# A change to a kernel

A Trainium2 kernel in raw Bass. Each change is traced through the code before it is run; then its result is given, and at the end why.

## The inputs

From the reference program:

~~~python
kernel_name = 'mk_xattn_seq_d2_seqx_r8_a2e3fc'
~~~

The reference program's inputs, by name, type and shape:

~~~text
x: float32 [4, 256, 256]
ctx_2048: float32 [4, 64, 256]
mask_Bx1xSxS2_ff0: float32 [4, 1, 256, 64]
L0_xattn_Wq: float32 [256, 256]
L0_xattn_bq: float32 [256]
L0_xattn_Wk: float32 [256, 64]
L0_xattn_bk: float32 [64]
L0_xattn_Wv: float32 [256, 64]
L0_xattn_bv: float32 [64]
L0_xattn_Wo: float32 [256, 256]
L0_xattn_bo: float32 [256]
L0_xattn_gamma: float32 [256]
L0_xattn_beta: float32 [256]
L1_xattn_ln1_scale: float32 [256]
L1_xattn_ln1_offset: float32 [256]
L1_xattn_wq1: float32 [256, 2048]
L1_xattn_bq1: float32 [2048]
L1_xattn_wk1: float32 [256, 2048]
L1_xattn_bk1: float32 [2048]
L1_xattn_wv1: float32 [256, 2048]
L1_xattn_bv1: float32 [2048]
L1_xattn_wo1: float32 [2048, 256]
L1_xattn_bo1: float32 [256]
L1_xattn_bias_k1: float32 [1, 1, 16, 128]
L1_xattn_bias_v1: float32 [1, 1, 16, 128]
L1_xattn_ln2_scale: float32 [256]
L1_xattn_ln2_offset: float32 [256]
L1_xattn_wq2: float32 [256, 2048]
L1_xattn_bq2: float32 [2048]
L1_xattn_wk2: float32 [256, 2048]
L1_xattn_bk2: float32 [2048]
L1_xattn_wv2: float32 [256, 2048]
L1_xattn_bv2: float32 [2048]
L1_xattn_wo2: float32 [2048, 256]
L1_xattn_bo2: float32 [256]
L1_xattn_bias_k2: float32 [1, 1, 16, 128]
L1_xattn_bias_v2: float32 [1, 1, 16, 128]
L1_xattn_ln_mlp_scale: float32 [256]
L1_xattn_ln_mlp_offset: float32 [256]
L1_xattn_w_fc1: float32 [256, 1024]
L1_xattn_b_fc1: float32 [1024]
L1_xattn_w_fc2: float32 [1024, 256]
L1_xattn_b_fc2: float32 [256]
~~~

## The kernel

This version passes the check below. Parts that the changes do not touch are left out, as marked.

~~~python
from contextlib import ExitStack
import concourse.bass as bass
from concourse import mybir
F32, F32R = mybir.dt.float32, mybir.dt.float32r
ALU = mybir.AluOpType
ACT = mybir.ActivationFunctionType
AX_X = mybir.AxisListType.X
P = 128
B, S, S2, D = 4, 256, 64, 256
DC = D // P
TILES = B * S // P
NH, KVH, HD = 32, 8, 8
# ... lines 13 to 18 left out
CT = 32
LAYERS, H, K = 2, 16, 128
HP = H // 2
KEYS = S2 + 1
CK = B * S2
SLOTS = 4
# ... lines 25 to 29 left out
W_N = W_COL + 4
# ... lines 31 to 36 left out
SCALE0, SCALE1 = HD ** -0.5, K ** -0.5
N_FILLS = 8
WARM_UPS = 12
def some(n):
    return not (isinstance(n, int) and n <= 0)
def ln_of1(n):
    return TILES + n - 2
BATCHES = ((0, 2), (0, HALF), (HALF, HALF))
BATCH_END = (2, 2 + HALF, 2 + 2 * HALF)
def build(nc, x_tok, xT_d, ctxT_d, mask_d, w0_d, cols0_d, rows_d, heads_d, bo_d, ln_d, fc1_d, bfc1_d, fc2_d,
          blockmask_d, ident_d, out_d):
    with ExitStack() as ctx:
# ... lines 49 to 52 left out
        def over(name, shape, where, skip=0, dtype=F32R):
            return nc.alloc_sbuf_tensor_at(name, shape, dtype, offset=place[where] + 4 * skip)
# ... lines 55 to 62 left out
        X = sb("X", [P, TILES, D])
# ... lines 64 to 101 left out
        AC = sb("AC", [P, DC + 1, B, H, S2])
        VW = sb("VW", [P, B, HP, D])
        bo_rows = sb("bo_rows", [P, LAYERS, D])
        bias_acc = sb("bias_acc", [P, D])
        ln_all = sb("ln_all", [P, (LAYERS + 1) * 4])
        xn = [sb(f"xn{i}", [P, D]) for i in range(2)] + [over("xn2", [P, D], "oT0", 0, F32), over("xn3", [P, D], "y0", 0, F32)]
# ... lines 108 to 115 stand in the diff
        sm = sb("sm", [P, H])
        rs = sb("rs", [P, H])
        pT = pT0[:, 0:HP, :]
        fc1 = sb("fc1", [P, DC, F])
        bfc1 = sb("bfc1", [P, FC])
        fc2 = over("fc2", [P, FC, D], "kT0", 0, F32)
# ... lines 122 to 128 left out
        s_banks = pb("s_banks", [P, 4, 512])
        bank4 = pb("bank4", [P, 512])
        bank5 = pb("bank5", [P, 512])
        bank6 = pb("bank6", [P, 512])
        bank7 = pb("bank7", [P, 512])
# ... lines 134 to 137 left out
        o0_ps = bank7[:, :]
        oT0_ps = bank7[:, 0:D]
        wo0_ps = bank7[:, D:2 * D]
        v0_ps = bank5[:, 0:B * KVH * HD]
        first_q0_ps = [s_banks[:, 3, 0:S], bank7[:, 0:S]]
        first_hT_ps = [s_banks[:, 3, i * D:(i + 1) * D] for i in range(2)]
# ... lines 144 to 150 stand in the diff
            return kT_bank[layer][:, w % 2 * CK:w % 2 * CK + CK]
        def vT_ps(layer, w):
            return vT_bank[layer][:, w % 2 * CK:w % 2 * CK + CK]
        def ac_ps(layer, w):
# ... lines 155 to 159 left out
        sx_ps = s_banks[:, 0:2, :]
# ... lines 161 to 166 left out
        ident_in, bv_in, ln_in = (sem(n) for n in ("ident_in", "bv_in", "ln_in"))
# ... lines 168 to 176 left out
        s0_mm, sc0_done, mx0_done, sub0_done, exp0_done = (
            sem(n) for n in ("s0_mm", "sc0_done", "mx0_done", "sub0_done", "exp0_done"))
# ... lines 179 to 182 left out
        w_in = [sem(f"w_in{w}") for w in range(SLOTS)]
# ... lines 184 to 189 left out
        kT_mm, kT_out, vT_mm, vT_out, ac_mm, ac_out, bqk_mm, bqk_out = (
            sem(n) for n in ("kT_mm", "kT_out", "vT_mm", "vT_out", "ac_mm", "ac_out", "bqk_mm", "bqk_out"))
# ... lines 192 to 195 left out
        hT_mm, hT_out, s_mm, sx_done, mx_done, sub_done, exp_done, sm_done, rs_done, pm_done = (
            sem(n) for n in ("hT_mm", "hT_out", "s_mm", "sx_done", "mx_done", "sub_done", "exp_done", "sm_done",
                             "rs_done", "pm_done"))
        half_mm, half_sx, half_mx, half_sub, half_exp, half_sm, half_rs, half_pm = (
            sem(n) for n in ("half_mm", "half_sx", "half_mx", "half_sub", "half_exp", "half_sm", "half_rs", "half_pm"))
        pT_mm, pT_out, o_mm, x_done = (sem(n) for n in ("pT_mm", "pT_out", "o_mm", "x_done"))
# ... lines 202 to 252 left out
        def _(pool):
# ... lines 254 to 384 left out
            for half in range(TILES // HALF):
# ... lines 386 to 391 left out
                pool.wait_ge(m_done, BATCH_END[half + 1])
# ... lines 393 to 395 left out
        def _(act):
# ... lines 397 to 407 left out
            def q_out(b):
# ... lines 409 to 411 left out
                for c in range(DC):
                    nc.scalar.activation(qT0[:, c], q0_ps[c], ACT.Identity, bias=bq_s[:, c:c + 1],
                                         scale=SCALE0).then_inc(q0_out, 1)
            def exp0(i, p, c):
                act.wait_ge(sub0_done, DC * i + c + 1)
                x = sc0[p][:, c * RT * HT * S2:(c + 1) * RT * HT * S2]
                nc.scalar.activation(x, x, ACT.Exp).then_inc(exp0_done, 1)
# ... lines 419 to 424 left out
            def vo0_copy(i):
                act.wait_ge(pv0_mm, i + 1)
                nc.scalar.copy(vo0[:], vo0_ps.rearrange("p (j t) -> p j t", j=4)).then_inc(vo0_out, 1)
            def oT0_copy(i):
                act.wait_ge(oT0_mm, i + 1)
                nc.scalar.copy(oT0[:], oT0_ps.rearrange("p (c t) -> p c t", c=DC)).then_inc(oT0_out, 1)
            def kT_copies(h, w, layer=0):
                act.wait_ge(kT_mm, h + 2)
                for j in range(2):
                    nc.scalar.activation(kT[:, w + j], kT_ps(layer, w + j), ACT.Identity,
                                         bias=kv_cols[:, C_K, bass.ds(h + j, 1)]).then_inc(kT_out, 1)
            def vT_copies(h, w, layer=0):
                act.wait_ge(vT_mm, h + 2)
                for j in range(2):
                    nc.scalar.activation(vT[:, w + j], vT_ps(layer, w + j), ACT.Identity,
                                         bias=kv_cols[:, C_V, bass.ds(h + j, 1)]).then_inc(vT_out, 1)
            def ac_copy(h, hh, w, layer=0):
                act.wait_ge(ac_mm, h + 1)
                nc.scalar.copy(AC[:, 0:DC, :, hh, :].rearrange("p c b a t -> p c b (a t)"),
                               ac_ps(layer, w).rearrange("p c (b t) -> p c b t", b=B)).then_inc(ac_out, 1)
            def bqk_copy(k, hh, layer=0):
# ... lines 446 to 451 stand in the diff
                nc.scalar.copy(VW[rows_to, 1::2, hp, :].rearrange("p b a d -> p b (a d)"), vw_ps(layer, w)[S2:P])\
                    .then_inc(vw_odd_out, 1)
            def hT_out_of(ps, n, p, layer):
                at = 4 * layer
                for c in range(DC):
                    nc.scalar.activation(hT[p][:, c], ps[:, c * P:(c + 1) * P], ACT.Identity,
                                         bias=ln_all[:, at + DC + c:at + DC + c + 1],
                                         scale=ln_all[:, at + c:at + c + 1]).then_inc(hT_out, 1)
            def tile0(b, p, first=False, last=False):
                i = 2 * b + p
                w1, w2 = 2 * p, 2 * p + 1
                h1, h2 = SLOTS * b + w1, SLOTS * b + w2
                hp = bass.ds(i, 1)
                next_tile = not (last and p == 1)
                if not (first and p == 0):
                    kT_copies(h1, w1)
                pT0_copy(i, 0)
                vT_copies(h1, w1)
# ... lines 470 to 479 stand in the diff
                if p == 0 and not last:
                    q_out(b + 1)
# ... lines 482 to 494 stand in the diff
                act.wait_ge(q0_mm, c + 1)
                nc.scalar.activation(qT0[:, c], first_q0_ps[c], ACT.Identity, bias=bq_s[:, c:c + 1], scale=SCALE0)\
                    .then_inc(q0_out, 1)
            kT_copies(0, 0)
# ... lines 499 to 508 left out
            def hT_copies(n, p, layer):
                act.wait_ge(hT_mm, n + 1)
                act.wait_ge(s_mm, n - 1)
                hT_out_of(hT_ps, n, p, layer)
            def exp1(n):
                act.wait_ge(sub_done, n + 1)
                nc.scalar.activation(px[:], px[:], ACT.Exp, scale=SCALE1).then_inc(exp_done, 1)
            def pT_copies(n):
                for g in range(2):
                    act.wait_ge(pT_mm, 2 * n + g + 1)
# ... lines 519 to 522 left out
            def hTm_copies(i):
                act.wait_ge(hTm_mm, i + 2)
                at = 4 * LAYERS
                for t in range(i, i + 2):
                    if t >= 2:
                        act.wait_ge(hTm_lo, t - 1)
                    for c in range(DC):
                        nc.scalar.activation(hTm[t % 2][:, c], hTm_ps[t][:, c * P:(c + 1) * P],
                                             ACT.Identity, bias=ln_all[:, at + DC + c:at + DC + c + 1],
                                             scale=ln_all[:, at + c:at + c + 1]).then_inc(hTm_out, 1)
# ... lines 533 to 538 left out
            def attention(layer):
                def pair(n, first=False, last=False):
                    for p in range(2):
                        if last and p == 1 and layer + 1 < LAYERS:
# ... lines 543 to 550 stand in the diff
                            exp1(n + p)
                        if last and p == 0 and layer + 1 == LAYERS:
                            hTm_copies(0)
                        pT_copies(n + p)
                        if not last:
                            hT_copies(n + p + 2, p, layer)
                            if first and layer + 1 == LAYERS:
                                fc_high(2 * p)
                                fc_high(2 * p + 1)
                        elif layer + 1 < LAYERS:
                            hT_copies(n + p + 2, p, layer + 1)
                        elif p == 0:
                            hTm_copies(2)
                n0 = layer * TILES
                if layer == 0:
                    oT0_copy(TILES - 1)
                pair(n0, first=True)
                with act.Fori(1, B - 1) as b:
                    pair(b * 2 + n0)
                pair(n0 + TILES - 2, last=True)
            attention(0)
            def pair1(k, at, w, last=False):
# ... lines 573 to 593 stand in the diff
                    k = half * FC + f
                    act.wait_ge(g_mm, k + 1)
                    if k >= GELUS:
# ... lines 597 to 602 left out
        def _(dve):
            dve.wait_ge(w0_in, 16)
            for c in range(DC):
                nc.vector.tensor_copy(
                    wk_rep[:, c].rearrange("p (k g d) -> p k g d", k=KVH, g=G),
                    w0[:, c, D:D + KVH * HD].rearrange("p (k d) -> p k d", k=KVH).unsqueeze(2)
                    .to_broadcast([P, KVH, G, HD])).then_inc(wkrep_done, 1)
# ... lines 610 to 613 left out
            for c in range(DC):
                dve.wait_ge(kT0_out, c + 1)
                nc.vector.tensor_tensor(
                    kblk[:, c], kT0[:, c, 0:S2].unsqueeze(1).to_broadcast([P, HT, S2]),
                    head_of_row[:, :].unsqueeze(2).to_broadcast([P, HT, S2]), ALU.mult).then_inc(kblk_done, 1)
            def tile_of(i):
                return X[:, bass.ds(i, 1), :].rearrange("p a d -> p (a d)")
            def ln_moments(x, n):
                if some(n):
                    dve.wait_ge(ln_done, n)
                nc.vector.bn_stats(stats[:], x).then_inc(ln_stats, 1)
                dve.wait_ge(ln_stats, n + 1)
                nc.vector.tensor_copy(carrier[:], stats[:, 0:1])
                nc.vector.bn_aggr(mv[:], stats[:]).then_inc(ln_mv, 1)
            def ln_normal(out, x, n):
                dve.wait_ge(ln_rstd, n + 1)
                nc.vector.tensor_scalar(out, x, mv[:, 0:1], rstd[:], ALU.subtract, ALU.mult).then_inc(ln_done, 1)
            def batch_moments(k):
                first, n = BATCHES[k]
                done = BATCH_END[k] - n
                if k:
                    dve.wait_ge(m_mv, done)
                for j in range(n):
                    nc.vector.bn_stats(stats4[:, j, :], tile_of(first + j)).then_inc(m_stats, 1)
                if k:
                    dve.wait_ge(m_done, done)
                for j in range(n):
                    dve.wait_ge(m_stats, done + j + 1)
                    nc.vector.bn_aggr(mv4[:, j, :], stats4[:, j, :]).then_inc(m_mv, 1)
            def batch_normal(k):
                first, n = BATCHES[k]
                dve.wait_ge(m_rstd, k + 1)
                for j in range(n):
                    if k == 1:
                        dve.wait_ge(hT_mm, LAYERS * TILES)
                    elif k == 2:
                        dve.wait_ge(hTm_mm, j + 1)
                    nc.vector.tensor_scalar(xn[j][:], tile_of(first + j), mv4[:, j, 0:1], rstd4[:, j:j + 1],
                                            ALU.subtract, ALU.mult).then_inc(m_done, 1)
# ... lines 653 to 657 left out
            def masked0(i, p, c):
# ... lines 659 to 661 left out
                nc.vector.tensor_tensor(half0(p, c), s0_ps.rearrange("p r (g t) -> p (r g) t", t=S2),
                                        mask[:, bass.ds(i, 1), :].to_broadcast([P, RT * HT, S2]), ALU.add)\
                    .then_inc(sc0_done, 1)
            def max0(i, p, c):
                dve.wait_ge(sc0_done, DC * i + c + 1)
                nc.vector.tensor_reduce(max_of0(c), half0(p, c), AX_X, ALU.max).then_inc(mx0_done, 1)
            def sub0(i, p, c):
                dve.wait_ge(mx0_done, DC * i + c + 1)
                nc.vector.tensor_tensor(half0(p, c), half0(p, c), max_of0(c).unsqueeze(2)
                                        .to_broadcast([P, RT * HT, S2]), ALU.subtract).then_inc(sub0_done, 1)
            def out0(i, p):
                dve.wait_ge(o0_mm, i + 1)
                o = o0_ps.rearrange("p (j e) -> p j e", e=CT)
                nc.vector.reciprocal(rden0[:].rearrange("p (j a) -> p j a", a=2), o[:, :, 2 * HD:2 * VO])\
                    .then_inc(rden0_done, 1)
                dve.wait_ge(rden0_done, i + 1)
                nc.vector.tensor_tensor(
                    o0[p][:].rearrange("p (j a d) -> p j a d", a=2, d=HD),
                    o[:, :, 0:2 * HD].rearrange("p j (a d) -> p j a d", a=2),
                    rden0[:].rearrange("p (j a) -> p j a", a=2).unsqueeze(3).to_broadcast([P, NH // 2, 2, HD]), ALU.mult)\
                    .then_inc(o0_done, 1)
            def residual0(i):
                dve.wait_ge(wo0_mm, i + 1)
                if some(i):
                    dve.wait_ge(ln_done, i)
                dve.wait_ge(xbo_done, i + 1)
                nc.vector.tensor_tensor(y0[:], wo0_ps, tile_of(i), ALU.add).then_inc(y0_done, 1)
                dve.wait_ge(y0_done, i + 1)
                ln_moments(y0[:], i)
            def normal0(i):
                if some(i):
                    dve.wait_ge(z1_done, i)
                ln_normal(z0[:], y0[:], i)
            def bias_v_add(h, w, layer):
                dve.wait_ge(w_in[w], (h - w) * 4 + 16)
                column = bias_v_at(h, layer)
                if isinstance(h, int) and h % H == 0:
                    if layer:
                        dve.wait_ge(out_bias_mm, layer)
                    nc.vector.tensor_scalar(bias_acc[:], ring[w][:, W_O:], column, None, ALU.mult)                        .then_inc(bias_added, 1)
                else:
                    dve.wait_ge(bias_added, h)
                    nc.vector.scalar_tensor_tensor(bias_acc[:], ring[w][:, W_O:], column, bias_acc[:],
                                                   ALU.mult, ALU.add).then_inc(bias_added, 1)
            def out_bias_of(layer):
                dve.wait_ge(out_bias_mm, layer + 1)
                dve.wait_ge(bo_in, 32)
                nc.vector.tensor_tensor(bo_rows[:, layer, :], bo_rows[:, layer, :], out_bias_ps, ALU.add)\
                    .then_inc(out_bias_done, 1)
            def vw_even(h, hp, w, layer=0):
                dve.wait_ge(vw_mm, h + 1)
# ... lines 713 to 718 stand in the diff
                h1, h2 = SLOTS * b + w1, SLOTS * b + w2
                hp = bass.ds(i, 1)
                next_tile = not (last and p == 1)
                if not next_tile:
                    dve.wait_ge(x1_done, 2)
                    batch_moments(0)
                if not (first and p == 0):
                    out0(i - 1, 1 - p)
                if next_tile:
                    masked0(i + 1, 1 - p, 0)
                if not (first and p == 0):
                    residual0(i - 1)
                if next_tile:
                    max0(i + 1, 1 - p, 0)
# ... lines 733 to 751 stand in the diff
            v_ps = v0_ps.rearrange("p (b k d) -> p b k d", b=B, k=KVH)
            bv = rows[:, 4 * D:].rearrange("p (k d) -> p k d", k=KVH).unsqueeze(1).to_broadcast([P, B, KVH, HD])
            for half in range(2):
                part = slice(S2 * half, S2 * half + S2)
                nc.vector.tensor_tensor(vblk[part, :, :, HD * half:HD * half + HD], v_ps[part], bv[part], ALU.add)\
# ... lines 757 to 770 left out
            def scores_out(n, b):
                dve.wait_ge(s_mm, n + 1)
                nc.vector.tensor_tensor(
                    sx[:, :, 0:S2], sx_ps.rearrange("p r (j t) -> p (r j) t", t=S2),
                    AC[:, DC, bass.ds(b, 1)].rearrange("p a h t -> p (a h) t"), ALU.add).then_inc(sx_done, 1)
                dve.wait_ge(sx_done, n + 1)
                nc.vector.tensor_reduce(mx[:], sx[:], AX_X, ALU.max).then_inc(mx_done, 1)
# ... lines 778 to 780 left out
            def sums(n):
                dve.wait_ge(exp_done, n + 1)
                nc.vector.tensor_reduce(sm[:], px[:], AX_X, ALU.add).then_inc(sm_done, 1)
                dve.wait_ge(sm_done, n + 1)
                nc.vector.reciprocal(rs[:], sm[:]).then_inc(rs_done, 1)
            def weights(n):
                dve.wait_ge(rs_done, n + 1)
                if some(n):
# ... lines 789 to 843 stand in the diff
                nc.vector.tensor_tensor(tile_of(i), tile_of(i), o_ps, ALU.add).then_inc(x_done, 1)
            def attention(layer):
                n0 = layer * TILES
                heads = layer * H + H
                def pair(b, first=False, last=False):
                    for p in range(2):
# ... lines 850 to 852 left out
                        ahead = p if last else i + 2
                        if first and p == 0:
                            first_tile(layer)
                            dve.wait_ge(hT_mm, n + 1)
# ... lines 857 to 868 left out
                        if last and p == 1 and not mlp:
                            dve.wait_ge(rs_done, n + 1)
                            dve.wait_ge(pT_mm, 2 * n)
# ... lines 872 to 874 left out
                        if not mlp:
                            dve.wait_ge(hT_mm, n + 1)
# ... lines 877 to 888 left out
            def pair1(k, at, w):
                h, hp = 2 * k, bass.ds(at, 1)
                for j in range(2):
                    bias_v_add(h + j, w + j, 1)
                    vw_even(h + j, hp, w + j, 1)
# ... lines 894 to 902 stand in the diff
                dve.wait_ge(g_out, k + 1)
                if k == FC:
                    dve.wait_ge(y_mm, HALF)
                nc.vector.tensor_copy(gTh[:, f], gelu[:, k % GELUS]).then_inc(g_hi, 1)
                dve.wait_ge(g_hi, k + 1)
                nc.vector.tensor_tensor(gTl[:, f], gelu[:, k % GELUS], gTh[:, f].bitcast(F32), ALU.subtract)\
                    .then_inc(g_lo, 1)
            def y_out(i):
                dve.wait_ge(xb2_done, i + 1)
                dve.wait_ge(y_mm, i + 1)
                nc.vector.tensor_tensor(tile_of(i), tile_of(i), y_ps[i % len(y_ps)], ALU.add).then_inc(y_done, 1)
# ... lines 914 to 916 left out
            dve.wait_ge(x_done, LAYERS * TILES)
# ... lines 918 to 929 left out
        def _(pe):
            def mm(out, lhsT, rhs, k=0, n=1, **kw):
                return nc.tensor.matmul(out, lhsT, rhs, start=(k == 0), stop=(k == n - 1), **kw)
# ... lines 933 to 947 left out
            def q0(b, i=None):
# ... lines 949 to 952 left out
                else:
                    pe.wait_ge(xt_in, 16)
                    if some(i):
                        pe.wait_ge(bqk_out, i)
# ... lines 957 to 1010 left out
            def turn_o0(i, p):
                pe.wait_ge(o0_done, i + 1)
                for c in range(DC):
                    last = nc.tensor.transpose(oT0_ps[:, c * P:(c + 1) * P], o0[p][:, c * P:(c + 1) * P], ident[:])
                last.then_inc(oT0_mm, 1)
            def wo0(i):
                pe.wait_ge(oT0_out, i + 1)
                for c in range(DC):
                    last = mm(wo0_ps, oT0[:, c], w0[:, c, D + 2 * KVH * HD:], c, DC, skip_group_check=True)
                last.then_inc(wo0_mm, 1)
            def keys(h, w, layer=0):
                pe.wait_ge(w_in[w], (h - w) * 4 + 16)
                if some(h):
                    pe.wait_ge(kT_out, h - w % 2)
                for c in range(DC):
                    last = mm(kT_ps(layer, w), ring[w][:, W_K + c * K:W_K + (c + 1) * K], ctxT[:, c], c, DC,
                              skip_group_check=True)
                last.then_inc(kT_mm, 1)
            def vals(h, w, layer=0):
                if some(h):
                    pe.wait_ge(vT_out, h - w % 2)
                for c in range(DC):
                    last = mm(vT_ps(layer, w), ring[w][:, W_V + c * K:W_V + (c + 1) * K], ctxT[:, c], c, DC,
                              skip_group_check=True)
                last.then_inc(vT_mm, 1)
            def ac(h, w, layer=0):
                pe.wait_ge(kT_out, h + 1)
                if layer == 1:
                    pe.wait_ge(ac_out, h - 1)
                elif some(h):
                    pe.wait_ge(vw_even_out, h)
                    pe.wait_ge(vw_odd_out, h)
                for j in range(DC):
                    last = mm(ac_ps(layer, w)[:, j], ring[w][:, W_QT + j * P:W_QT + (j + 1) * P], kT[:, w],
                              skip_group_check=True)
                last.then_inc(ac_mm, 1)
            def bqk(k, h, w, layer=0):
                pe.wait_ge(headcols, k + 1)
                if some(k):
                    pe.wait_ge(bqk_out, k)
                for j in range(2):
                    last = mm(bqk_ps(layer, w + j), bq_now[:, w + j:w + j + 1].to_broadcast([P, P]), kT[:, w + j], skip_group_check=True)
                last.then_inc(bqk_mm, 1)
            def vw(h, w, layer=0):
                pe.wait_ge(vT_out, h + 1)
                if layer == 1:
# ... lines 1057 to 1063 stand in the diff
                last.then_inc(vw_mm, 1)
            def hT_turn(ps, n, p):
                if isinstance(n, int) and n < 2:
                    pe.wait_ge(m_done, n + 1)
                else:
                    pe.wait_ge(ln_done, ln_of1(n) + 1)
# ... lines 1070 to 1075 stand in the diff
                h1, h2 = SLOTS * b + w1, SLOTS * b + w2
                next_tile = not (last and p == 1)
                if not (first and p == 0):
                    keys(h1, w1)
                    keys(h2, w2)
                    turn_back0(i - 1)
                turn0(i, p, 0)
                vals(h1, w1)
                vals(h2, w2)
                if not (first and p == 0):
# ... lines 1086 to 1110 stand in the diff
                    pe.wait_ge(hT_out, 2 * DC)
                bqk(i, h1, w1)
            keys(0, 0)
            keys(1, 1)
# ... lines 1115 to 1124 left out
            def hT_turn_ahead(n, p):
                pe.wait_ge(hT_out, DC * n)
                hT_turn(hT_ps, n, p)
            def scores(n, p, b):
                pe.wait_ge(hT_out, DC * n + DC)
                if some(n):
                    pe.wait_ge(sx_done, n)
                for half in range(2):
                    for c in range(DC):
                        last = mm(sx_ps[:, half], hT[p][:, c],
# ... lines 1135 to 1150 stand in the diff
                for j in range(4):
                    hp = 4 * g + j
                    last = nc.tensor.transpose(pT_ps[g][:, j * P:(j + 1) * P],
                                               pm[:, 2 * hp:2 * hp + 2, :].rearrange("p h t -> p (h t)"), ident[:])
                last.then_inc(pT_mm, 1)
            def bias_row(layer):
                pe.wait_ge(bias_added, (layer + 1) * H)
                mm(out_bias_ps, ones[:], bias_acc[:]).then_inc(out_bias_mm, 1)
# ... lines 1159 to 1162 left out
            def first_turn_values(n):
# ... lines 1164 to 1167 left out
                pe.wait_ge(half_pm, n // TILES * 2 + 1)
                half_turn(n, 0)
                values(n, 0, halfway=rest)
            def values(n, b, halfway=None):
                if some(n):
                    pe.wait_ge(x_done, n)
                for hp in range(HP):
                    if halfway and hp == HP // 2:
                        halfway()
                    if hp % 4 == 0:
                        pe.wait_ge(pT_out, 2 * n + hp // 4 + 1)
                    last = mm(o_ps, pT[:, hp], VW[:, bass.ds(b, 1), hp, :].rearrange("p a d -> p (a d)"), hp, HP)
                last.then_inc(o_mm, 1)
            def hTm_turn(i):
                if i == 0:
                    pe.wait_ge(hT_out, LAYERS * TILES * DC)
# ... lines 1184 to 1191 left out
            def fc1_product(half, f):
                if f == 0:
                    pe.wait_ge(fc_lo, 4)
                    pe.wait_ge(hTm_lo, (half + 1) * HALF)
                if half or f >= 2:
                    pe.wait_ge(g_out, half * FC + f - 1)
# ... lines 1198 to 1201 left out
            def attention(layer):
                n0 = layer * TILES
                heads = layer * H + H
                def pair(b, first=False, last=False):
                    n = n0 + 2 * b
                    mlp = last and layer + 1 == LAYERS
                    for p in range(2):
# ... lines 1209 to 1216 stand in the diff
                            scores(n + 2, 0, b + 1)
                        elif not mlp:
                            for w in range(2):
                                vals(heads + w, w, layer + 1)
# ... lines 1221 to 1223 left out
                        if last and p == 1 and not mlp:
                            pe.wait_ge(half_pm, 2)
# ... lines 1226 to 1235 left out
                        if mlp and p == 0:
                            hTm_turn(2)
                            values(n + p, b)
                            pe.wait_ge(sx_done, LAYERS * TILES)
                            for f in range(2):
# ... lines 1241 to 1273 stand in the diff
            pe.wait_ge(hT_out, DC * (TILES + 2))
# ... lines 1275 to 1282 stand in the diff
                    if half == 0 and f >= 6:
                        hTm_turn(2 * f - 8)
                    fc1_product(half, f)
                order = [(j, f) for j in range(2) for f in range(FC - 1)] + [(j, FC - 1) for j in range(2)] \
                    + [(j, f) for j in range(2, HALF) for f in range(FC)]
                for j, f in order:
# ... lines 1289 to 1291 left out
                    if j == 0:
                        pe.wait_ge(g_lo, half * FC + f + 1)
# ... lines 1294 to 1297 left out
def kernel(**inputs):
# ... lines 1299 to 1309 left out
    heads = np.zeros((LAYERS, H, P, W_N), np.float32)
# ... lines 1311 to 1353 left out
~~~

## The check

Each version is built for the chip and then run in the instruction-level simulator with its race detector on. The run must end, and the outputs must be finite and agree with the reference within bounds. A version can fail by a data race, a semaphore race, a deadlock, NaN or inf, wrong values, a read of memory that it has not written, or a refusal by the build. The simulator fills memory that was never written with NaN and refuses most reads of bytes that still belong to an earlier tile.

## Change 1, to the kernel above

~~~diff
--- before.py
+++ after.py
@@ -108,8 +108,8 @@
         hT = [over(f"hT{i}", [P, DC, P], "qT0", i * DC * P, F32) for i in range(2)]
         sx = sb("sx", [P, H, KEYS])
         pxm = sb("pxm", [P, 2, H * KEYS])
-        vo0 = over("vo0", [P, 4, P], "pxm", 0, F32)
-        vblk_now = over("vblk_now", [P, KVH, CT], "pxm", 4 * P, F32)
+        vo0 = over("vo0", [P, 4, P], "pxm", H * KEYS + HP * S2, F32)
+        vblk_now = over("vblk_now", [P, KVH, CT], "pxm", HP * KEYS, F32)
         px = pxm[:, 0, :].rearrange("p (h t) -> p h t", t=KEYS)
         pm = pxm[:, 1, 0:H * S2].rearrange("p (h t) -> p h t", t=S2)
         mx = sb("mx", [P, H])
@@ -144,7 +144,8 @@
         kT_bank = [bank4[:, :], s_banks[:, 2, :]]
         vT_bank = [bank5[:, :], s_banks[:, 3, :]]
         ac_bank = [[bank6[:, :], bank6[:, :]], [s_banks[:, 0, :], s_banks[:, 1, :]]]
-        vw_bank = [[bank6[:, :], bank6[:, :]], [bank5[:, :], bank7[:, :]]]
+        vw_bank = [[bank6[:, :], bank6[:, :]], [bank5[:, :], bank7[:, :]], [bank6[:, :], bank5[:, :]]]
+        first_sx_ps = [[s_banks[:, 0, :], s_banks[:, 1, :]], [bank6[:, :], s_banks[:, 3, :]]]
         bqk_bank = [s_banks[:, 3, :], bank4[:, :]]
         out_bias_ps = s_banks[:, 2, 0:D]
         def kT_ps(layer, w):
@@ -446,6 +447,9 @@
                 act.wait_ge(bqk_mm, k + 1)
                 nc.scalar.copy(AC[:, DC, :, hh, :], bqk_bank[layer].rearrange("p (h b t) -> p b h t", h=2, b=B))\
                     .then_inc(bqk_out, 1)
+            def first_exp(layer):
+                act.wait_ge(half_sub, layer + 1)
+                nc.scalar.activation(px[:, 0:HP], px[:, 0:HP], ACT.Exp, scale=SCALE1).then_inc(half_exp, 1)
             def vw_odd(h, hp, w, layer=0):
                 act.wait_ge(vw_mm, h + 1)
                 rows_to = slice(S2 * (w % 2), S2 * (w % 2) + S2)
@@ -470,10 +474,15 @@
                 if not (first and p == 0):
                     oT0_copy(i - 1)
                 pT0_copy(i, 1)
+                if not next_tile:
+                    act.wait_ge(ln_in, 16)
+                    act.wait_ge(hT_mm, 2)
+                    for n in range(2):
+                        hT_out_of(first_hT_ps[n], n, n, 0)
                 ac_copy(h1, bass.ds(h1, 1), w1)
                 pT0_copy(i, 2)
-                vw_odd(h1, hp, w1)
                 if next_tile:
+                    vw_odd(h1, hp, w1)
                     exp0(i + 1, 1 - p, 0)
                 pT0_copy(i, 3)
                 ac_copy(h2, bass.ds(h2, 1), w2)
@@ -482,13 +491,14 @@
                 if next_tile:
                     exp0(i + 1, 1 - p, 1)
                 else:
-                    act.wait_ge(ln_in, 16)
-                    act.wait_ge(hT_mm, 2)
-                    for n in range(2):
-                        hT_out_of(first_hT_ps[n], n, n, 0)
+                    first_exp(0)
                 vo0_copy(i)
-                vw_odd(h2, hp, w2)
+                if next_tile:
+                    vw_odd(h2, hp, w2)
                 bqk_copy(i, bass.ds(h1, 2))
+                if not next_tile:
+                    vw_odd(h1, hp, w1, 2)
+                    vw_odd(h2, hp, w2, 2)
             act.wait_ge(kv_cols_done, 2)
             act.wait_ge(bqs_done, 1)
             for c in range(DC):
@@ -543,8 +553,6 @@
                             act.wait_ge(kv_cols_done, 6)
                             kT_copies(layer * H + H, 0, layer + 1)
                         if first and p == 0:
-                            act.wait_ge(half_sub, layer + 1)
-                            nc.scalar.activation(px[:, 0:HP], px[:, 0:HP], ACT.Exp, scale=SCALE1).then_inc(half_exp, 1)
                             act.wait_ge(sub_done, n + 1)
                             nc.scalar.activation(px[:, HP:], px[:, HP:], ACT.Exp, scale=SCALE1).then_inc(exp_done, 1)
                         else:
@@ -573,21 +581,25 @@
                 h, hp = 2 * k, bass.ds(at, 1)
                 after = (w + 2) % SLOTS
                 ac_copy(h, bass.ds(2 * at, 1), w, 1)
-                vw_odd(h, hp, w, 1)
                 if not last:
+                    vw_odd(h, hp, w, 1)
                     kT_copies(h + 2, after, 1)
                 ac_copy(h + 1, bass.ds(2 * at + 1, 1), w + 1, 1)
-                vw_odd(h + 1, hp, w + 1, 1)
                 if not last:
+                    vw_odd(h + 1, hp, w + 1, 1)
                     vT_copies(h + 2, after, 1)
                 bqk_copy(k, bass.ds(2 * at, 2), 1)
+                if last:
+                    for j in range(2):
+                        vw_odd(h + j, hp, w + j, 1)
             vT_copies(H, 0, 1)
             act.wait_ge(o_mm, TILES)
             with act.Fori(SLOTS, LAYERS * SLOTS - 1) as r:
                 for k in range(2):
                     pair1(2 * r + k, 2 * r + k - HP, 2 * k)
-            for k in range(2):
-                pair1(LAYERS * HP - 2 + k, HP - 2 + k, 2 * k, last=k == 1)
+            pair1(LAYERS * HP - 2, HP - 2, 0)
+            first_exp(1)
+            pair1(LAYERS * HP - 1, HP - 1, 2, last=True)
             attention(1)
             for half in range(TILES // HALF):
                 for f in range(FC):
@@ -713,6 +725,38 @@
                 rows_to = slice(S2 * (w % 2), S2 * (w % 2) + S2)
                 nc.vector.tensor_copy(VW[rows_to, 0::2, hp, :].rearrange("p b a d -> p b (a d)"),
                                       vw_ps(layer, w)[0:S2]).then_inc(vw_even_out, 1)
+            def divide(h, done):
+                nc.vector.tensor_tensor(pm[:, h, :], px[:, h, 0:S2], rs[:, h].unsqueeze(2)
+                                        .to_broadcast([P, HP, S2]), ALU.mult).then_inc(done, 1)
+            def add_bqk(h, layer, half, done):
+                nc.vector.tensor_tensor(sx[:, h, 0:S2], first_sx_ps[layer][half].rearrange("p (j t) -> p j t", t=S2),
+                                        AC[:, DC, 0, h, :], ALU.add).then_inc(done, 1)
+            def maximum(h, done):
+                nc.vector.tensor_reduce(mx[:, h], sx[:, h, :], AX_X, ALU.max).then_inc(done, 1)
+            def subtract(h, done):
+                nc.vector.tensor_tensor(px[:, h, :], sx[:, h, :], mx[:, h].unsqueeze(2).to_broadcast([P, HP, KEYS]),
+                                        ALU.subtract).then_inc(done, 1)
+            def total(h, done):
+                nc.vector.tensor_reduce(sm[:, h], px[:, h, :], AX_X, ALU.add).then_inc(done, 1)
+            def first_half(layer):
+                h0 = slice(0, HP)
+                dve.wait_ge(bqk_out, layer * HP + HP // 2)
+                dve.wait_ge(half_mm, layer + 1)
+                add_bqk(h0, layer, 0, half_sx)
+                dve.wait_ge(half_sx, layer + 1)
+                maximum(h0, half_mx)
+                dve.wait_ge(half_mx, layer + 1)
+                subtract(h0, half_sub)
+            def first_half_weights(layer):
+                h0 = slice(0, HP)
+                dve.wait_ge(half_exp, layer + 1)
+                total(h0, half_sm)
+                dve.wait_ge(half_sm, layer + 1)
+                nc.vector.reciprocal(rs[:, h0], sm[:, h0]).then_inc(half_rs, 1)
+                if layer:
+                    dve.wait_ge(pT_mm, 2 * layer * TILES)
+                dve.wait_ge(half_rs, layer + 1)
+                divide(h0, half_pm)
             def tile0(b, p, first=False, last=False):
                 i = 2 * b + p
                 w1, w2 = 2 * p, 2 * p + 1
@@ -733,19 +777,22 @@
                     sub0(i + 1, 1 - p, 0)
                 else:
                     batch_normal(0)
-                vw_even(h1, hp, w1)
                 if next_tile:
+                    vw_even(h1, hp, w1)
                     masked0(i + 1, 1 - p, 1)
                 if not (first and p == 0):
                     normal0(i - 1)
                 if next_tile:
                     max0(i + 1, 1 - p, 1)
                     sub0(i + 1, 1 - p, 1)
+                else:
+                    first_half(0)
                 bias_v_add(h1, w1, 0)
                 bias_v_add(h2, w2, 0)
-                vw_even(h2, hp, w2)
-                if not next_tile:
-                    out0(i, p)
+                if next_tile:
+                    vw_even(h2, hp, w2)
+                else:
+                    first_half_weights(0)
             dve.wait_ge(fills, N_FILLS)
             dve.wait_ge(bv_in, 16)
             dve.wait_ge(v0_mm, 1)
@@ -789,55 +836,34 @@
                     dve.wait_ge(pT_mm, 2 * n)
                 nc.vector.tensor_tensor(pm[:], px[:, :, 0:S2], rs[:].unsqueeze(2).to_broadcast([P, H, S2]),
                                         ALU.mult).then_inc(pm_done, 1)
-            def divide(h, done):
-                nc.vector.tensor_tensor(pm[:, h, :], px[:, h, 0:S2], rs[:, h].unsqueeze(2)
-                                        .to_broadcast([P, HP, S2]), ALU.mult).then_inc(done, 1)
             def first_tile(layer):
                 n = layer * TILES
-                h0, h1 = slice(0, HP), slice(HP, H)
-                def add_bqk(h, half, done):
-                    nc.vector.tensor_tensor(sx[:, h, 0:S2], sx_ps[:, half].rearrange("p (j t) -> p j t", t=S2),
-                                            AC[:, DC, 0, h, :], ALU.add).then_inc(done, 1)
-                def maximum(h, done):
-                    nc.vector.tensor_reduce(mx[:, h], sx[:, h, :], AX_X, ALU.max).then_inc(done, 1)
-                def subtract(h, done):
-                    nc.vector.tensor_tensor(px[:, h, :], sx[:, h, :], mx[:, h].unsqueeze(2).to_broadcast([P, HP, KEYS]),
-                                            ALU.subtract).then_inc(done, 1)
-                def total(h, done):
-                    nc.vector.tensor_reduce(sm[:, h], px[:, h, :], AX_X, ALU.add).then_inc(done, 1)
+                h1 = slice(HP, H)
+                w = SLOTS - 2
+                heads = layer * H + H - 2
                 dve.wait_ge(bqk_out, (layer + 1) * HP)
-                dve.wait_ge(half_mm, layer + 1)
-                add_bqk(h0, 0, half_sx)
-                dve.wait_ge(half_sx, layer + 1)
-                maximum(h0, half_mx)
                 dve.wait_ge(s_mm, n + 1)
-                add_bqk(h1, 1, sx_done)
-                dve.wait_ge(half_mx, layer + 1)
-                subtract(h0, half_sub)
+                add_bqk(h1, layer, 1, sx_done)
                 dve.wait_ge(sx_done, n + 1)
                 maximum(h1, mx_done)
                 dve.wait_ge(mx_done, n + 1)
                 subtract(h1, sub_done)
+                for j in range(2):
+                    vw_even(heads + j, bass.ds(HP - 1, 1), w + j, 1 if layer else 2)
                 if layer == 0:
-                    residual0(TILES - 1)
-                dve.wait_ge(half_exp, layer + 1)
-                total(h0, half_sm)
-                dve.wait_ge(half_sm, layer + 1)
-                nc.vector.reciprocal(rs[:, h0], sm[:, h0]).then_inc(half_rs, 1)
-                if some(n):
-                    dve.wait_ge(pT_mm, 2 * n)
-                dve.wait_ge(half_rs, layer + 1)
-                divide(h0, half_pm)
-                out_bias_of(layer)
-                if layer == 0:
-                    normal0(TILES - 1)
-                ln_moments(tile_of(2), ln_of1(n + 2))
+                    out0(TILES - 1, 1)
                 dve.wait_ge(exp_done, n + 1)
                 total(h1, sm_done)
                 dve.wait_ge(sm_done, n + 1)
                 nc.vector.reciprocal(rs[:, h1], sm[:, h1]).then_inc(rs_done, 1)
                 dve.wait_ge(rs_done, n + 1)
                 divide(h1, pm_done)
+                if layer == 0:
+                    residual0(TILES - 1)
+                out_bias_of(layer)
+                if layer == 0:
+                    normal0(TILES - 1)
+                ln_moments(tile_of(2), ln_of1(n + 2))
             def x_add(n, i):
                 dve.wait_ge(o_mm, n + 1)
                 dve.wait_ge(xbias_done, n + 1)
@@ -894,9 +920,14 @@
             dve.wait_ge(hcols2_in, 16)
             for k in range(2):
                 pair1(HP + k, k, 2 * k)
-            with dve.Fori(SLOTS + 1, LAYERS * SLOTS) as r:
+            with dve.Fori(SLOTS + 1, LAYERS * SLOTS - 1) as r:
                 for k in range(2):
                     pair1(2 * r + k, 2 * r + k - HP, 2 * k)
+            pair1(LAYERS * HP - 2, HP - 2, 0)
+            first_half(1)
+            for j in range(2):
+                bias_v_add(LAYERS * H - 2 + j, SLOTS - 2 + j, 1)
+            first_half_weights(1)
             attention(1)
             def gelu_parts(k):
                 f = k % FC
@@ -1057,7 +1088,7 @@
                     pe.wait_ge(vw_even_out, h - 1)
                     pe.wait_ge(vw_odd_out, h - 1)
                 else:
-                    pe.wait_ge(ac_out, h + 1)
+                    pe.wait_ge(ac_out, h + 1 if layer == 0 else H)
                 for pair_of in range(2):
                     at = slice(pair_of * P, (pair_of + 1) * P)
                     last = mm(vw_ps(layer, w)[:, pair_of], vT[:, w, at], ring[w][:, W_O:], skip_group_check=True)
@@ -1070,6 +1101,20 @@
                 for c in range(DC):
                     last = nc.tensor.transpose(ps[:, c * P:(c + 1) * P], xn[p][:, c * P:(c + 1) * P], ident[:])
                 last.then_inc(hT_mm, 1)
+            def first_scores(layer, half):
+                n = layer * TILES
+                pe.wait_ge(hT_out, DC * n + DC)
+                pe.wait_ge(ac_out, layer * H + (half + 1) * HP)
+                if layer == 0:
+                    pe.wait_ge(sc0_done, DC * TILES)
+                elif half == 0:
+                    pe.wait_ge(x_done, n)
+                else:
+                    pe.wait_ge(vT_out, LAYERS * H)
+                for c in range(DC):
+                    last = mm(first_sx_ps[layer][half], hT[0][:, c],
+                              AC[:, c, 0, half * HP:(half + 1) * HP, :].rearrange("p h t -> p (h t)"), c, DC)
+                last.then_inc(s_mm if half else half_mm, 1)
             def tile0(b, p, first=False, last=False):
                 i = 2 * b + p
                 w1, w2 = 2 * p, 2 * p + 1
@@ -1086,25 +1131,29 @@
                     turn_o0(i - 1, 1 - p)
                 if next_tile:
                     s0(i + 1, 1 - p, 0)
+                else:
+                    pe.wait_ge(bqk_out, i)
+                    for n in range(2):
+                        hT_turn(first_hT_ps[n], n, n)
                 turn0(i, p, 1)
                 if not (first and p == 0):
                     wo0(i - 1)
-                ac(h1, w1)
+                if next_tile:
+                    ac(h1, w1)
+                else:
+                    ac(h1, w1)
+                    first_scores(0, 0)
                 turn0(i, p, 2)
-                vw(h1, w1)
                 if next_tile:
+                    vw(h1, w1)
                     s0(i + 1, 1 - p, 1)
                 turn0(i, p, 3)
                 ac(h2, w2)
                 if p == 0 and not last:
                     q0(b + 1, i)
-                if not next_tile:
-                    if some(i):
-                        pe.wait_ge(bqk_out, i)
-                    for n in range(2):
-                        hT_turn(first_hT_ps[n], n, n)
                 values0(i, b)
-                vw(h2, w2)
+                if next_tile:
+                    vw(h2, w2)
                 if next_tile:
                     pe.wait_ge(q0_out, DC * (b + 1 if p == 0 and last else b + 2))
                 else:
@@ -1135,16 +1184,6 @@
                            AC[:, c, bass.ds(b, 1), half * HP:(half + 1) * HP, :].rearrange("p a h t -> p (a h t)"),
                            c, DC)
                 last.then_inc(s_mm, 1)
-            def first_scores(layer):
-                n = layer * TILES
-                pe.wait_ge(hT_out, DC * n + DC)
-                if some(n):
-                    pe.wait_ge(sx_done, n)
-                for half in range(2):
-                    for c in range(DC):
-                        last = mm(sx_ps[:, half], hT[0][:, c],
-                                  AC[:, c, 0, half * HP:(half + 1) * HP, :].rearrange("p h t -> p (h t)"), c, DC)
-                    last.then_inc(s_mm if half else half_mm, 1)
             def half_turn(n, g):
                 if some(n):
                     pe.wait_ge(pT_out, 2 * n)
@@ -1209,8 +1248,14 @@
                         if p == 0:
                             if mlp:
                                 hTm_turn(0)
+                            if first and layer == 0:
+                                pe.wait_ge(half_sx, 1)
                             scores(n + 1, 1, b)
                             if first:
+                                if layer == 0:
+                                    turn_o0(TILES - 1, 1)
+                                    wo0(TILES - 1)
+                                bias_row(layer)
                                 pe.wait_ge(vw_even_out, heads)
                                 pe.wait_ge(vw_odd_out, heads)
                         elif not last:
@@ -1241,33 +1286,33 @@
                                 fc1_product(0, f)
                         else:
                             values(n + p, b)
-                pe.wait_ge(ac_out, heads)
+                first_scores(layer, 1)
                 if layer == 0:
                     turn_back0(TILES - 1)
-                first_scores(layer)
-                if layer == 0:
-                    turn_o0(TILES - 1, 1)
-                    wo0(TILES - 1)
-                bias_row(layer)
+                for j in range(2):
+                    vw(heads - 2 + j, SLOTS - 2 + j, 1 if layer else 2)
                 pair(0, first=True)
                 with pe.Fori(1, B - 1) as b:
                     pair(b)
                 pair(B - 1, last=True)
             attention(0)
-            def pair1(k, w, last=False):
+            def pair1(k, w, ahead=False, last=False):
                 h, after = 2 * k, (w + 2) % SLOTS
+                if last:
+                    for j in range(2):
+                        ac(h + j, w + j, 1)
+                    bqk(k, h, w, 1)
+                    return
                 ac(h, w, 1)
-                if not last:
-                    keys(h + 2, after, 1)
+                keys(h + 2, after, 1)
                 vw(h, w, 1)
-                if not last:
-                    keys(h + 3, after + 1, 1)
+                if ahead:
+                    first_scores(1, 0)
+                keys(h + 3, after + 1, 1)
                 ac(h + 1, w + 1, 1)
-                if not last:
-                    vals(h + 2, after, 1)
+                vals(h + 2, after, 1)
                 vw(h + 1, w + 1, 1)
-                if not last:
-                    vals(h + 3, after + 1, 1)
+                vals(h + 3, after + 1, 1)
                 bqk(k, h, w, 1)
             pe.wait_ge(sx_done, TILES)
             pe.wait_ge(pT_out, 2 * TILES)
@@ -1275,8 +1320,8 @@
             with pe.Fori(SLOTS, LAYERS * SLOTS - 1) as r:
                 for k in range(2):
                     pair1(2 * r + k, 2 * k)
-            for k in range(2):
-                pair1(LAYERS * HP - 2 + k, 2 * k, last=k == 1)
+            pair1(LAYERS * HP - 2, 0, ahead=True)
+            pair1(LAYERS * HP - 1, 2, last=True)
             attention(1)
             for half in range(TILES // HALF):
                 for f in range(0 if half else 2, FC):
~~~

### Trace

Step 1. Hunks, in order.
- `vo0` moves to float offset 1552 of `pxm`, `vblk_now` to 520.
- `vw_bank` gains a third row (bank6, bank5). `first_sx_ps` is new: layer 0 uses s_banks 0 and 1, layer 1 uses bank6 and s_banks 3.
- Act gains `first_exp` (`half_sub`, `half_exp`).
- Act `tile0`: the `hT_out_of` pair moves up, behind `pT0_copy(i, 1)`. `first_exp(0)` is added, and the last tile's `vw_odd` calls move to the end.
- Act attention loses the half exp. Act `pair1` reorders `vw_odd` when last, with `first_exp(1)` before the last pair.
- DVE helpers move up, and `first_half` and `first_half_weights` are new.
- DVE `tile0`: the last tile drops `vw_even` and `out0(i, p)` and gains the two halves.
- DVE `first_tile` is rebuilt, taking the late `vw_even`, `out0` and `residual0`. The layer 1 loop is one trip shorter, with a peeled pair.
- PE `vw`: new count for `ac_out`. `first_scores(layer, half)` is new.
- PE `tile0`: the `hT_turn` pair moves up to the place of `s0(i + 1, 1 - p, 0)`, before `turn0(i, p, 1)` and `wo0(i - 1)`. `first_scores(0, 0)` comes after `ac(h1)`, and the last tile's `vw` moves out.
- PE attention and `pair1` are reordered, with `ahead=True` for the early half of layer 1.

Step 2. Overlay. KEYS is 65, so `pxm` holds 2 * 1040 = 2080 floats. px's first half is 0..519, and `vblk_now` is 520..775, inside px's second half. pm's first half starts at 1040 and ends at 1551. `vo0` is 1552..2063, which is pm's second half. The early half softmax touches only 0..519 and 1040..1551, so it is disjoint from both. The sizes fit. Any other tensor laid over `pxm` in left-out lines is not visible.

Step 3. `first_scores(0, 0)` writes s_banks 0. Could tile 7's layer-0 scores still be read there? `pe.wait_ge(sc0_done, DC * TILES)` asks for 16, and `masked0` gives 2 per tile over 8 tiles, the last ones during tile 6. That full count closes it. The AC operand is heads 0..7, and the wait `ac_out >= 8` covers them.

Step 4. `hT` lies over `qT0`. Could the earlier `hT_out_of` overwrite qT0 before tile 7's score matmuls read it? Act waits for `hT_mm` 2, set by transposes that PE issues after the tile 6 calls to s0(7, ...). The Trainium skill's TensorE page says matmuls start and complete in program order, so those reads are finished. It closes.

Step 5. s_banks 3 holds both `first_hT_ps` and `bqk_bank[0]`. `pe.wait_ge(bqk_out, i)` at i = 7 means that bqk 0..6 have been evacuated. The following bqk(7) waits for `hT_out` 2 * DC. The bank is ordered.

Step 6. Can PE get past the moved `hT_turn` at i = 7? It executes, for n = 0, `pe.wait_ge(m_done, n + 1)`, thus m_done >= 1. The printed producer of m_done is `batch_normal`, on DVE. The DVE order in `tile0` for i = 7, with next_tile false, is:
- wait `x1_done` 2, then `batch_moments(0)`;
- `out0(6, 0)`;
- `residual0(6)`;
- `batch_normal(0)`, in the else branch after sub0;
- - then `normal0(6)` and `first_half(0)`.

`out0(6, 0)` waits `o0_mm` 7. That comes from turn_back0(6), which PE issues near the top of tile 7 before `turn0(i, p, 0)`, so it can be met.

`residual0(6)` opens with `dve.wait_ge(wo0_mm, i + 1)`, where the argument is 6, so it asks for wo0_mm >= 7.

Step 7. Who supplies the seventh `wo0_mm`? Only `wo0` increments it, once per call, with `last.then_inc(wo0_mm, 1)`. Tile 0 skips `wo0(i - 1)` (first and p == 0). Tiles 1 to 6 call wo0(0) to wo0(5), so the count is 6 on entering tile 7. The seventh is wo0(6), inside tile 7. The remaining call, wo0(TILES - 1), is in attention, later still.

PE in tile 7, after the change:
- keys(14), keys(15), turn_back0(6), turn0(7, 1, 0), vals(14), vals(15), turn_o0(6, 0);
- `pe.wait_ge(bqk_out, 7)`;
- hT_turn(n = 0), waiting for m_done >= 1;
- hT_turn(n = 1), waiting for m_done >= 2;
- turn0(7, 1, 1);
- wo0(6), which would bring wo0_mm to 7.

So wo0(6) stands behind the wait on m_done, and m_done stands behind residual0(6), which waits on wo0(6). That is a cycle of two engines.

Step 8. Could another source break the cycle? `batch_moments(0)` raises `m_stats` and `m_mv`, not `m_done`. `batch_normal(0)` is called once, in tile 7, after `residual0`. Its position is shown by the unchanged context: residual0, then the max0 and sub0 branch, then `else: batch_normal(0)`. Pool only waits on m_done (`pool.wait_ge(m_done, BATCH_END[half + 1])`).

Could PE take the `ln_done` branch instead? The loop passes n as the Python integers 0 and 1, so the m_done branch is taken. A wait blocks everything behind it in that engine's stream, so PE cannot reach wo0(6). In the old order the hT turns came after wo0(6), ac(h1), vw(h1), turn0(3) and ac(h2), so DVE got its seventh wo0_mm first.

Step 9. Do other engines get stuck too? Act at i = 7 finishes oT0_copy(6), since turn_o0(6) was issued, then blocks. `pT0_copy(i, 1)` depends on turn0(7, 1, 1), which lies behind the PE wait. `hT_mm` 2 is never reached. No engine feeds either missing count.

Step 10. Remaining places, briefly.
- `vw(..., 2)` waits `ac_out` 16 before bank6 is rewritten, and the delayed `vw_even` and `vw_odd` read by the same `vw_ps(2, w)`, so the bank names agree.
- In `first_tile`, `vw_even` precedes `out0(7, 1)` and `residual0(7)`. PE runs scores(1), turn_o0(7), wo0(7) and bias_row before the `vw_even_out` wait, which looks consistent.
- The DVE layer 1 loop has trips 5 and 6 plus a peeled pair at k = 14, and the last pair by the two `bias_v_add` calls after `first_half(1)` and the `vw_even` calls in `first_tile`. That agrees with PE and Act, whose peeled pairs are 14 and 15.
- The new vector instructions have at most one PSUM input each and fp32-sized data. Nothing illegal is printed.

None of this is reached before the stop in tile 7.

Step 11. Weighing. The cycle of step 7 holds on every schedule, since it rests only on program order within PE and within DVE and on exact counts: 6 available against 7 asked, 0 against 1. It comes in the last layer-0 tile, before any of the new score or softmax instructions run. No earlier race is visible in the changed overlay. The forecast is that the run stalls, with PE waiting on m_done and DVE on wo0_mm.

Verdict before the run: it deadlocks (chance of passing: 3 in 100).

### Result

The version deadlocked.

~~~text
DeadlockException: Deadlock detected!
simulate(): machine quiescent with 42 timeline(s) still parked — deadlock:
  core 0 I-122: parked on SemWait { wait: SyncWait { sync_type: semaphore, id: 167, ant_name: Some("vw_mm"), wait_mode: sem_ge_reg, wait_value: None, wait_reg: Some("SP_tmp_119") }, receive_overhead_ns: 0 }
  core 0 I-1751: parked on SemWait { wait: SyncWait { sync_type: semaphore, id: 143, ant_name: Some("wo0_mm"), wait_mode: sem_ge_imm, wait_value: Some(7), wait_reg: None }, receive_overhead_ns: 11 }
  core 0 I-3157: parked on SemWait { wait: SyncWait { sync_type: semaphore, id: 213, ant_name: Some("m_done"), wait_mode: sem_ge_imm, wait_value: Some(1), wait_reg: None }, receive_overhead_ns: 29 }
  core 0 I-329: parked on SemWait { wait: SyncWait { sync_type: semaphore, id: 116, ant_name: Some("ln_mv"), wait_mode: sem_ge_imm, wait_value: Some(7), wait_reg: None }, receive_overhead_ns: 35 }
[cut]
~~~

## Trying a fix

Step 7 found this: the stops on `wo0_mm` 7 and `m_done` 1 are its cycle, `residual0(6)` against `hT_turn` ahead of `wo0(6)`. Hidden behind it, `ac(15)` asks `vw_even_out` 15 although `vw(14)` now follows in `attention`; it needs `ac_out` 15 for bank6.

~~~diff
--- before.py
+++ after.py
@@ -1065,8 +1065,10 @@
                               skip_group_check=True)
                 last.then_inc(vT_mm, 1)
-            def ac(h, w, layer=0):
+            def ac(h, w, layer=0, after_ac=False):
                 pe.wait_ge(kT_out, h + 1)
                 if layer == 1:
                     pe.wait_ge(ac_out, h - 1)
+                elif after_ac:
+                    pe.wait_ge(ac_out, h)
                 elif some(h):
                     pe.wait_ge(vw_even_out, h)
@@ -1132,8 +1134,4 @@
                 if next_tile:
                     s0(i + 1, 1 - p, 0)
-                else:
-                    pe.wait_ge(bqk_out, i)
-                    for n in range(2):
-                        hT_turn(first_hT_ps[n], n, n)
                 turn0(i, p, 1)
                 if not (first and p == 0):
@@ -1142,4 +1140,7 @@
                     ac(h1, w1)
                 else:
+                    pe.wait_ge(bqk_out, i)
+                    for n in range(2):
+                        hT_turn(first_hT_ps[n], n, n)
                     ac(h1, w1)
                     first_scores(0, 0)
@@ -1149,5 +1150,5 @@
                     s0(i + 1, 1 - p, 1)
                 turn0(i, p, 3)
-                ac(h2, w2)
+                ac(h2, w2, after_ac=not next_tile)
                 if p == 0 and not last:
                     q0(b + 1, i)
~~~

With `wo0(6)` issued first, DVE reaches `batch_normal(0)` and Act's early `hT_out_of` pair is fed. `ac(15)` then waits for the copy of `ac(14)`; `ac(14)` itself waited for both copies of `vw(13)`, so bank6 stays ordered. The half scores and softmax remain early. The main risk is a bank or overlay in left-out lines, or another count in the reordered layer 1 code; the printed counts there close. Chance of passing: 77 in 100.

The patched version passed the check.

The pass confirms that the two edits together let every engine finish with right values; the patched version was not run on a chip. They cure both waits. The turns still stand before `ac(h1, w1)` and the early half scores remain, but the turns no longer precede `turn0(i, p, 1)` and `wo0(i - 1)`. Putting `batch_normal(0)` before `residual0(i - 1)` on DVE may also mend the cycle; `batch_normal(0)` waits for `m_rstd`, whose producer is in left-out lines, and it helps only if that producer does not itself wait for `residual0(6)`. The `ac` branch was not run alone.

## Why change 1 failed

The rule is the code's own waits and counts: an engine's wait holds back all that follows it in program order, so a producer must not stand behind a wait that needs its own increment. Before the change PE issued wo0(6) ahead of the turns, and `vw(h1, w1)` ahead of `ac(h2, w2)`, so both sets of counts could be met. Both faults would hang a chip as well.

The trace in hindsight. The forecast was right, by the real cause. Step 7 decided it, and the result settles the cycle.

Step 1 says `first_tile` is "taking the late `vw_even`, `out0` and `residual0`", but `residual0(TILES - 1)` was already there and only moved later.

Step 10 raises no fault, yet missed one: ac(15) waits for 15 on `vw_even_out` and `vw_odd_out`, where 14 is available. The patched version replaces that wait. Step 9's link from `pT0_copy` to `turn0` rests on left-out bodies. Step 10's other closures lie past the stop, so the first run does not test them; the patched version keeps those lines and its run shows no fault in them.

To carry over. When a change moves a waiting block earlier on one engine, or moves a producer out of a tile, list each wait now ahead of the old neighbours or of the moved producer, and recount on every engine, the waiting one included, what must be issued first, including waits in unchanged helpers such as `ac`.
